# A change to a kernel

A Trainium2 kernel in raw Bass. Each change is traced through the code before it is run; then its result is given, and at the end why.

## The inputs

The reference program's inputs, by name, type and shape:

~~~text
x: float32 [8, 256, 256]
ctx_1024: float32 [8, 256, 256]
mask_SxS2_bk1: bool [256, 256]
L0_attn_Wq: float32 [256, 256]
L0_attn_Wk: float32 [256, 256]
L0_attn_Wv: float32 [256, 256]
L0_attn_Wg: float32 [256, 256]
L0_attn_bg: float32 [256]
L0_attn_Wo: float32 [256, 256]
L0_attn_bo: float32 [256]
L0_attn_ln_gamma: float32 [256]
L0_attn_ln_beta: float32 [256]
L0_xattn_Wq: float32 [256, 256]
L0_xattn_bq: float32 [256]
L0_xattn_Wk: float32 [256, 256]
L0_xattn_bk: float32 [256]
L0_xattn_Wv: float32 [256, 256]
L0_xattn_bv: float32 [256]
L0_xattn_Wo: float32 [256, 256]
L0_xattn_bo: float32 [256]
L0_ffn_router_w: float32 [256, 8]
L0_ffn_router_b: float32 [8]
L0_ffn_w1: float32 [8, 256, 2048]
L0_ffn_b1: float32 [8, 2048]
L0_ffn_w2: float32 [8, 1024, 256]
L0_ffn_b2: float32 [8, 256]
L1_attn_Wq: float32 [256, 1024]
L1_attn_Wk: float32 [256, 1024]
L1_attn_Wv: float32 [256, 1024]
L1_attn_Wo: float32 [1024, 256]
L1_attn_bo: float32 [256]
L1_xattn_w_q: float32 [256, 256]
L1_xattn_b_q: float32 [256]
L1_xattn_w_k: float32 [256, 256]
L1_xattn_b_k: float32 [256]
L1_xattn_w_v: float32 [256, 256]
L1_xattn_b_v: float32 [256]
L1_xattn_w_o: float32 [256, 256]
L1_xattn_b_o: float32 [256]
L1_ffn_router_w: float32 [256, 8]
L1_ffn_gate_proj: float32 [8, 256, 704]
L1_ffn_up_proj: float32 [8, 256, 704]
L1_ffn_down_proj: float32 [8, 704, 256]
~~~

## The kernel

This version passes the check below. Parts that the changes do not touch are left out, as marked.

~~~python
import concourse.bass as bass
from concourse import mybir
from contextlib import ExitStack
F32 = mybir.dt.float32
F32R = mybir.dt.float32r
BF16 = mybir.dt.bfloat16
U32 = mybir.dt.uint32
I32 = mybir.dt.int32
U8 = mybir.dt.uint8
ALU = mybir.AluOpType
ACT = mybir.ActivationFunctionType
AXX = mybir.AxisListType.X
ds = bass.ds
P = 128
BATCH = 8
SEQ = 256
DM = 256
TT = SEQ // P
DT = DM // P
TILES = BATCH * TT
HEADS = 16
# ... lines 22 to 25 left out
def await_ge(eng, sem, value):
    if not (isinstance(value, int) and value <= 0):
        eng.wait_ge(sem, value)
# ... lines 29 to 39 left out
    def sb(self, name, shape, dt=F32):
        return self.ctx.enter_context(self.nc.sbuf_tensor(f"{self.name}_{name}", shape, dt))
    def bank(self, name):
        return self.ctx.enter_context(self.nc.psum_tensor(f"{self.name}_{name}", [P, BANK], F32))
    def sem(self, name):
        s = self.nc.alloc_semaphore(f"{self.name}_{name}")
        Scope.taken.append(s)
        return s
# ... lines 48 to 58 left out
def raw_weights(nc, ctx, name, w, dh):
    DI = HEADS * dh
# ... lines 61 to 64 left out
    if dh == 16:
        wo_v = w["wo"].rearrange("(t h d) n -> h d t n", h=P // 32, d=dh)
        loads += [(wo[32 * i + dh * part:32 * i + dh * part + dh, :, :], wo_v[i])
                  for i in range(P // 32) for part in range(2)]
    else:
        loads += [(wo[:, :, :], w["wo"].rearrange("(k p) n -> p k n", p=P))]
    return raws + [wo], loads
def load_ahead(sp, loads, arrived):
    for dst, src in loads:
        sp.dma_start(dst, src).then_inc(arrived, 16)
    if loads:
        sp.wait_ge(arrived, 16 * len(loads))
def split_weights(nc, name, weights, raws, loads):
    with ExitStack() as ctx:
        sc = Scope(nc, ctx, name + "w")
        s_hi, s_lo, s_load = sc.sem("high"), sc.sem("low"), sc.sem("load")
        def flat(t):
            return t[:, :, :].rearrange("p a b -> p (a b)")
        block = ctx.enter_context(nc.Block())
        @block.sync
        def _(sp):
            load_ahead(sp, loads, s_load)
        @block.scalar
        def _(act):
            for (hi, _), raw in zip(weights, raws):
                act.activation(flat(hi), flat(raw), ACT.Copy).then_inc(s_hi, 1)
        @block.vector
        def _(dve):
            for n, ((hi, lo), raw) in enumerate(zip(weights, raws)):
                dve.wait_ge(s_hi, n + 1)
                dve.tensor_tensor(flat(lo), flat(raw), flat(hi), ALU.subtract).then_inc(s_lo, 1)
            dve.wait_ge(s_lo, len(weights))
def retention_layer(nc, name, x, consts, w, next_loads):
    dh = 16
    HPT = P // dh
    KH = 4
    ROWS = KH * dh
    VROWS = 2 * dh
    PTW = 3 * P
    RING = 4
    PRING = 8
    ident = consts["ident"]
    USES = [("hT", 0, "dve", 3), ("q", 0, "dve", 5), ("k", 0, "dve", 7), ("v", 0, "act", 10), ("g", 0, "dve", 12)]
    PER = {"hT": 1, "q": 1, "k": 1, "v": 2, "g": 1}
    NF = len(USES)
    BACK_STEPS = 15
    ORDER = [8 * tile + hd for tile in range(2) for hd in (0, 4, 2, 6, 1, 5, 3, 7)]
    K_HI, K_LO = (9, 11, 12, 13), (10, 12, 13, 14)
    def emptied(b, j):
        e = USES[j][2]
        per = sum(PER[u[0]] for u in USES if u[2] == e)
        return e, b * per + sum(PER[u[0]] for u in USES[:j + 1] if u[2] == e)
    with ExitStack() as ctx:
        sc = Scope(nc, ctx, name)
        sb, bank, sem = sc.sb, sc.bank, sc.sem
        raws = [sb(f"{n}_raw", [P, DT, DM]) for n in ("wq", "wk", "wv", "wg")]
        split = [[sb(f"{n}_{part}", [P, DT, DM], F32R) for part in ("hi", "lo")] for n in ("wq", "wk", "wv", "wg")]
        wq, wk, wv, wg = split
        wo = sb("wo", [P, DT, DM])
        bo = sb("bo", [P, DM])
        bg = sb("bg", [P, DM])
        lng = sb("lng", [P, DM])
        lnb = sb("lnb", [P, DM])
        qdec = sb("qdec", [P, DT, SEQ])
        kdec = sb("kdec", [P, DT, SEQ])
        Q_all = sb("Q_all", [P, DT, SEQ])
        K_all = sb("K_all", [P, DT, SEQ])
        keep = sb("keep", [P, PTW])
        stats = sb("stats", [P, TT, 6])
        mv = sb("mv", [P, TT, 2])
        vareps = sb("vareps", [P, TT])
        rstd = sb("rstd", [P, TT])
        h = sb("h", [P, TT, DM])
        hT = [sb(f"hT_{part}", [P, DT, SEQ], F32R) for part in ("hi", "lo")]
        QT, KT = ([[sb(f"{t}{n}_{part}", shape, F32R) for part in ("hi", "lo")] for n in range(2)]
                  for t, shape in (("QT", [P, DT, SEQ]), ("KT", [P, KH, DT, SEQ])))
        V = [sb(f"V{n}", [P, TT, HEADS, VROWS]) for n in range(2)]
# ... lines 142 to 148 stand in the diff
        vareps2 = sb("vareps2", [P, TT])
        rstd2 = sb("rstd2", [P, TT])
        Y = sb("Y", [P, TT, DM])
        YT = sb("YT", [P, DT, SEQ])
        SCO = [bank(f"SCO{n}") for n in range(RING)]
        O = [bank(f"O{n}") for n in range(2)]
        FB = bank("FB")
        BB = bank("BB")
        s_load = sem("load")
        s_xload = [sem(f"xload{n}") for n in range(2)]
        s_ahead = sem("ahead")
        s_stats = sem("stats")
        s_tick = sem("tick")
        s_mom = sem("moments")
        s_veps = sem("vareps")
        s_rstd = sem("rstd")
        s_h = sem("h")
        s_xb = sem("xb")
        s_ff = sem("front_filled")
        s_fa = sem("front_act")
        s_fd = sem("front_dve")
        s_whi = sem("weights_hi")
        s_wlo = sem("weights_lo")
        s_fhi = sem("hT_hi")
        s_qhi = sem("q_hi")
        s_qlo = sem("q_lo")
        s_khi = sem("k_hi")
        s_klo = sem("k_lo")
        s_th = sem("tanh")
# ... lines 178 to 183 stand in the diff
        s_ot = sem("o_transposed")
        s_st2 = sem("stats2")
        s_mom2 = sem("moments2")
        s_veps2 = sem("vareps2")
        s_rstd2 = sem("rstd2")
        s_y1 = sem("y_normed")
        s_y2 = sem("y_scaled")
        s_y3 = sem("y_shifted")
        s_y4 = sem("y_gated")
        s_yt = sem("y_transposed")
        s_ya = sem("yT")
        s_out = sem("outproj")
        s_x = sem("xdone")
        loads = [(t[:, :, :], w[n].rearrange("(k p) n -> p k n", p=P))
                 for t, n in zip(raws + [wo], ("wq", "wk", "wv", "wg", "wo"))]
        loads += [(t[:, :], w[n].unsqueeze(0).broadcast_to([P, DM]))
                  for t, n in ((bo, "bo"), (bg, "bg"), (lng, "gamma"), (lnb, "beta"))]
        loads += [(qdec[:, :, :], w["qdec"]), (kdec[:, :, :], w["kdec"]), (keep[:, :], w["keep"])]
        loads += [(consts["ident"][:, :], w["ident"]), (consts["mhalf"][:, :], w["mhalf"]),
                  (consts["parity"][:, :], w["parity"]), (consts["ln_eps"][:, :], w["ln_eps"]), (consts["ret_eps"][:, :], w["ret_eps"])]
        LOADED = 16 * len(loads)
        x_v = w["x"].rearrange("b (t p) n -> p (b t) n", p=P)
        block = ctx.enter_context(nc.Block())
        @block.sync
        def _(sp):
            sp.dma_start(x[:, 0:TT, :], x_v[:, 0:TT, :]).then_inc(s_xload[0], 16)
            for dst, src in loads:
                sp.dma_start(dst, src).then_inc(s_load, 16)
            sp.dma_start(x[:, TT:, :], x_v[:, TT:, :]).then_inc(s_xload[1], 16)
            load_ahead(sp, next_loads, s_ahead)
        @block.gpsimd
        def _(pool):
            pool.wait_ge(s_load, LOADED)
            def front(b):
                pool.wait_ge(s_mom, b * 2 + 2)
                pool.tensor_tensor(vareps[:, :], mv[:, :, 1], consts["ln_eps"][:, 0:TT], ALU.add).then_inc(s_veps, 1)
                pool.wait_ge(s_veps, b + 1)
                pool.tensor_tensor(rstd[:, :], vareps[:, :], consts["mhalf"][:, 0:TT], ALU.pow).then_inc(s_rstd, 1)
                pool.wait_ge(s_h, b * 2 + 2)
                for t in range(TT):
                    xt = x[:, ds(b * 2 + t, 1), :].rearrange("p a n -> p (a n)")
                    pool.tensor_tensor(xt, xt, bo[:, :], ALU.add).then_inc(s_xb, 1)
            def back_norm(b):
                pool.wait_ge(s_mom2, b * 2 + 2)
                pool.tensor_tensor(vareps2[:, :], mv2[:, :, 1], consts["ret_eps"][:, 0:TT], ALU.add).then_inc(s_veps2, 1)
                pool.wait_ge(s_veps2, b + 1)
                pool.tensor_tensor(rstd2[:, :], vareps2[:, :], consts["mhalf"][:, 0:TT], ALU.pow).then_inc(s_rstd2, 1)
            def back_affine(b):
                for t in range(TT):
                    pool.wait_ge(s_y1, b * 2 + t + 2)
                    pool.tensor_tensor(Y[:, t, :], Y[:, t, :], lng[:, :], ALU.mult).then_inc(s_y2, 1)
                for t in range(TT):
                    pool.wait_ge(s_y2, b * 2 + t + 1)
                    pool.tensor_tensor(Y[:, t, :], Y[:, t, :], lnb[:, :], ALU.add).then_inc(s_y3, 1)
            def q_low(b, par):
                pool.wait_ge(s_qhi, b + 1)
                pool.tensor_tensor(QT[par][1][:, :, :], Q_all[:, :, :], QT[par][0][:, :, :], ALU.subtract).then_inc(s_qlo, 1)
            def step(s, par, front_, heads, back):
                if front_:
                    front(s + 1)
                if back:
                    back_norm(s - 1)
                    back_affine(s - 1)
                if front_:
                    q_low(s + 1, 1 - par)
            front(0)
            q_low(0, 0)
            seq_steps(pool, step)
        @block.vector
        def _(dve):
            dve.sem_inc(s_x, 1)
            dve.sem_inc(s_y1, 1)
            for n in range(2):
                for e in range(2):
                    vz = V[n][:, :, :, :].rearrange("p t (g e) d -> p (t g) e d", e=2)
                    dve.memset(vz[:, :, e, dh * (1 - e):dh * (2 - e)], 0.0).then_inc(s_setup, 1)
            dve.wait_ge(s_xload[0], 16)
            def front(k, b, par):
                if k == 0:
                    for t in range(TT):
                        dve.bn_stats(stats[:, t, :], x[:, ds(b * 2 + t, 1), :].rearrange("p a n -> p (a n)"))\
                           .then_inc(s_stats, 1)
                    dve.wait_ge(s_stats, b * 2 + 2)
                    dve.sem_inc(s_tick, 1)
                    for t in range(TT):
                        dve.bn_aggr(mv[:, t, :], stats[:, t, :]).then_inc(s_mom, 1)
                if k == 2:
                    dve.wait_ge(s_rstd, b + 1)
                    await_ge(dve, s_ff, (b - 1) * NF + 1)
                    for t in range(TT):
                        dve.tensor_scalar(h[:, t, :], x[:, ds(b * 2 + t, 1), :].rearrange("p a n -> p (a n)"),
                                          mv[:, t, 0:1], rstd[:, t:t + 1], ALU.subtract, ALU.mult).then_inc(s_h, 1)
                for j, (kind, n, e, slot) in enumerate(USES):
                    if e != "dve" or k != slot + 1:
                        continue
                    if kind == "hT":
                        dve.wait_ge(s_fhi, b + 1)
                        hi, lo = (c[:, :, :].rearrange("p a b -> p (a b)") for c in hT)
                        dve.tensor_tensor(lo, FB[:, :], hi, ALU.subtract).then_inc(s_fd, 1)
                        continue
                    dve.wait_ge(s_ff, b * NF + j + 1)
                    if kind == "q":
                        await_ge(dve, s_qlo, b)
                        dve.tensor_tensor(Q_all[:, :, :].rearrange("p a b -> p (a b)"), FB[:, :],
                                          qdec[:, :, :].rearrange("p a b -> p (a b)"), ALU.mult).then_inc(s_fd, 1)
                    if kind == "k":
                        await_ge(dve, s_klo, b * KH)
                        dve.tensor_tensor(K_all[:, :, :].rearrange("p a b -> p (a b)"), FB[:, :],
                                          kdec[:, :, :].rearrange("p a b -> p (a b)"), ALU.mult).then_inc(s_fd, 1)
                    if kind == "g":
                        dve.tensor_tensor(gate[:, :, :], FB[:, :].rearrange("p (t n) -> p t n", t=TT),
                                          bg[:, :].unsqueeze(1).broadcast_to([P, TT, DM]), ALU.add).then_inc(s_fd, 1)
                if k in K_LO:
                    e = K_LO.index(k)
                    dve.wait_ge(s_khi, b * KH + (e + 1))
                    hi, lo = (c[:, e, :, :] for c in KT[par])
                    dve.scalar_tensor_tensor(lo, K_all[:, :, :], consts["parity"][:, e:e + 1], hi, ALU.mult, ALU.subtract)\
                       .then_inc(s_klo, 1)
                if k == 15:
                    dve.wait_ge(s_th, b + 1)
                    dve.scalar_tensor_tensor(swish2[par][:, :, :], th[:, :, :], 1.0, gate[:, :, :], ALU.add, ALU.mult)\
                       .then_inc(s_sw, 1)
            def back_part(k, b, par):
                if k == 3:
                    dve.wait_ge(s_ot, b + 2)
                    for t in range(TT):
                        dve.bn_stats(stats2[:, t, :], BB[:, t * DM:(t + 1) * DM]).then_inc(s_st2, 1)
                    dve.wait_ge(s_st2, b * 2 + 2)
                    dve.sem_inc(s_tick, 1)
                    for t in range(TT):
                        dve.bn_aggr(mv2[:, t, :], stats2[:, t, :]).then_inc(s_mom2, 1)
                if k == 6:
                    dve.wait_ge(s_rstd2, b + 1)
                    for t in range(TT):
                        dve.tensor_scalar(Y[:, t, :], BB[:, t * DM:(t + 1) * DM], mv2[:, t, 0:1], rstd2[:, t:t + 1],
                                          ALU.subtract, ALU.mult).then_inc(s_y1, 1)
                if k == 9:
                    dve.wait_ge(s_sw, b + 1)
                    for t in range(TT):
                        dve.wait_ge(s_y3, b * 2 + t + 1)
                        dve.scalar_tensor_tensor(Y[:, t, :], Y[:, t, :], 0.5, swish2[par][:, t, :], ALU.mult, ALU.mult)\
                           .then_inc(s_y4, 1)
                if k == 14:
                    dve.wait_ge(s_out, b + 2)
                    dve.wait_ge(s_xb, b * 2 + 2)
                    xs = x[:, ds(b * 2, 2), :].rearrange("p a n -> p (a n)")
                    dve.tensor_tensor(xs, BB[:, :], xs, ALU.add).then_inc(s_x, 1)
            def step(s, par, front_, heads, back):
                for k in range(HEADS if heads else BACK_STEPS):
                    g = s * HEADS + k
                    if front_:
                        front(k, s + 1, 1 - par)
# ... lines 336 to 343 stand in the diff
                if k == 3:
                    dve.wait_ge(s_load, LOADED)
                    for n in range(4):
                        dve.wait_ge(s_whi, n + 1)
                        dve.tensor_tensor(split[n][1][:, :, :], raws[n][:, :, :], split[n][0][:, :, :], ALU.subtract)\
                           .then_inc(s_wlo, 1)
                front(k, 0, 0)
            dve.wait_ge(s_xload[1], 16)
            seq_steps(dve, step)
            dve.wait_ge(s_x, BATCH + 1)
        @block.scalar
        def _(act):
            def front(k, b, par):
                for j, (kind, n, e, slot) in enumerate(USES):
                    if not (e == "act" or kind == "hT") or slot != k:
                        continue
                    act.wait_ge(s_ff, b * NF + j + 1)
                    if kind == "hT":
                        act.activation(hT[0][:, :, :].rearrange("p a b -> p (a b)"), FB[:, :], ACT.Copy).then_inc(s_fhi, 1)
                    else:
                        for e in range(2):
                            dst = V[par][:, :, :, :].rearrange("p t (g e) d -> p (t g) e d", e=2)[:, :, e, dh * e:dh * (e + 1)]
                            src = FB[:, :].rearrange("p (g e d) -> p g e d", e=2, d=dh)[:, :, e, :]
                            act.activation(dst, src, ACT.Copy).then_inc(s_fa, 1)
                if k == 7:
                    act.wait_ge(s_fd, emptied(b, 1)[1])
                    act.activation(QT[par][0][:, :, :].rearrange("p a b -> p (a b)"),
                                   Q_all[:, :, :].rearrange("p a b -> p (a b)"), ACT.Copy).then_inc(s_qhi, 1)
                if k in K_HI:
                    e = K_HI.index(k)
                    act.wait_ge(s_fd, emptied(b, 2)[1])
                    act.activation(KT[par][0][:, e, :, :].rearrange("p a b -> p (a b)"),
                                   K_all[:, :, :].rearrange("p a b -> p (a b)"), ACT.Copy,
                                   scale=consts["parity"][:, e:e + 1]).then_inc(s_khi, 1)
                if k == 14:
                    act.wait_ge(s_fd, emptied(b, NF - 1)[1])
                    await_ge(act, s_sw, b)
                    act.activation(th[:, :, :], gate[:, :, :], ACT.Tanh, scale=0.5).then_inc(s_th, 1)
            def back_part(k, b, par):
                if k == 1:
                    act.wait_ge(s_av, b * HEADS + HEADS)
                    act.wait_ge(s_ot, b + 1)
                    act.activation(OT[:, :, :].rearrange("p a b -> p (a b)"), O[par][:, :], ACT.Copy).then_inc(s_oe, 1)
                if k == 11:
                    act.wait_ge(s_yt, b + 1)
                    act.wait_ge(s_out, b + 1)
# ... lines 390 to 395 stand in the diff
                        front(k, s + 1, 1 - par)
            act.wait_ge(s_load, LOADED)
            for raw, (hi, _) in zip(raws, split):
                act.activation(hi[:, :, :].rearrange("p a b -> p (a b)"), raw[:, :, :].rearrange("p a b -> p (a b)"),
                               ACT.Copy).then_inc(s_whi, 1)
            for k in range(HEADS):
                front(k, 0, 0)
            seq_steps(act, step)
        @block.tensor
        def _(pe):
            pe.sem_inc(s_out, 1)
            pe.sem_inc(s_ot, 1)
            pe.wait_ge(s_setup, 4)
            pe.wait_ge(s_load, LOADED)
            pe.wait_ge(s_wlo, 4)
            def front(k, b, par):
                for j, (kind, n, _, slot) in enumerate(USES):
                    if slot != k:
                        continue
                    if j == 0:
                        e, v = emptied(b - 1, NF - 1)
                        pe.wait_ge(s_h, b * 2 + 2)
                    else:
                        e, v = emptied(b, j - 1)
                    await_ge(pe, s_fa if e == "act" else s_fd, v)
                    if kind == "hT":
                        for d in range(DT):
                            for t in range(TT):
                                c = d * SEQ + t * P
                                last = pe.transpose(FB[:, c:c + P], h[:, t, d * P:(d + 1) * P], ident[:, :])
                    if kind in ("q", "k"):
                        wt = wq if kind == "q" else wk
                        for i in range(2):
                            for kk in range(DT):
                                last = products(pe, FB[:, i * SEQ:(i + 1) * SEQ], [c[:, kk, i * P:(i + 1) * P] for c in wt],
                                                [c[:, kk, :] for c in hT], start=(kk == 0), stop=(kk == DT - 1))
                    if kind in ("v", "g"):
                        wt = wv if kind == "v" else wg
                        for t in range(TT):
                            for kk in range(DT):
                                last = products(pe, FB[:, t * DM:(t + 1) * DM], [c[:, kk, t * P:(t + 1) * P] for c in hT],
                                                [c[:, kk, :] for c in wt], start=(kk == 0), stop=(kk == DT - 1))
                    last.then_inc(s_ff, 1)
            def scores(s, k, par):
                g = s * HEADS + k
                if k == 0:
# ... lines 442 to 448 stand in the diff
                    for first, ks, qs in ((True, Kh, Ql), (False, Kl, Qh), (False, Kh, Qh)):
                        for i in (k, k + 1):
                            hd = ORDER[i]
                            tile, r, e = hd // HPT, ROWS * ((hd % HPT) // KH), hd % KH
                            last = pe.matmul(SCO[i % RING][:, st * SEQ:st * SEQ + SEQ - st * P],
                                             ks[r:r + ROWS, e, tile, st * P:(st + 1) * P],
                                             qs[r:r + ROWS, tile, st * P:SEQ], start=first,
# ... lines 456 to 462 stand in the diff
                    for i in range(k, k + 4):
                        hd = ORDER[i]
                        r, c = VROWS * ((hd % HPT) // 2), hd // HPT * SEQ
                        last = pe.matmul(O[par][r:r + VROWS, c + st * P:c + SEQ], V[par][:, st, hd, :],
                                         PT[i % PRING][:, st * SEQ:st * SEQ + SEQ - st * P],
                                         start=(st == 0 and hd % 2 == 0), stop=(st == TT - 1 and hd % 2 == 1),
                                         skip_group_check=True)
                last.then_inc(s_av, 4)
            def back_part(k, b, par):
                if k == 2:
                    pe.wait_ge(s_oe, b + 1)
                    pe.wait_ge(s_x, b + 1)
                    for t in range(TT):
                        for d in range(DT):
                            last = pe.transpose(BB[:, t * DM + d * P:t * DM + (d + 1) * P], OT[:, d, t * P:(t + 1) * P],
                                                ident[:, :])
                    last.then_inc(s_ot, 1)
                if k == 11:
                    pe.wait_ge(s_y4, b * 2 + 2)
                    for d in range(DT):
                        for t in range(TT):
                            c = d * SEQ + t * P
                            last = pe.transpose(BB[:, c:c + P], Y[:, t, d * P:(d + 1) * P], ident[:, :])
                    last.then_inc(s_yt, 1)
                if k == 13:
                    pe.wait_ge(s_ya, b + 1)
                    for t in range(TT):
                        for kk in range(DT):
                            last = pe.matmul(BB[:, t * DM:(t + 1) * DM], YT[:, kk, t * P:(t + 1) * P], wo[:, kk, :],
                                             start=(kk == 0), stop=(kk == DT - 1))
                    last.then_inc(s_out, 1)
            def step(s, par, front_, heads, back):
                for k in range(HEADS if heads else BACK_STEPS):
                    g = s * HEADS + k
                    if heads and k % 2 == 0:
                        scores(s, k, par)
                    if heads and k >= 5 and k % 4 == 1:
                        av(s, g - 5, k - 5, par)
                    if k == 1 and back:
                        av(s - 1, g - 5, k + HEADS - 5, 1 - par)
                    if front_:
                        front(k, s + 1, 1 - par)
                    if back:
                        back_part(k, s - 1, 1 - par)
            for k in range(HEADS):
                front(k, 0, 0)
            seq_steps(pe, step)
def expert_layer(nc, name, x, consts, w, top, hidden, next_loads, out=None):
    E = 8
    ROWS = BATCH * SEQ
    GR = SEQ
    GROUPS = (top * ROWS - E) // GR + E
    MORE = GROUPS - E
    SLOTS = GROUPS * GR
    MOST = ROWS // GR
    KT = top * TILES
    COLS = 2 if top == 1 else 5
    OHR = 4
    glu_bias = "b1" in w
    MT = [(m * P, min(P, hidden - m * P)) for m in range((hidden + P - 1) // P)]
    NM = len(MT)
    WHOLE = hidden // P
    REST = hidden - WHOLE * P
    LEAD = 3
    ident = consts["ident"]
    h_rows = nc.dram_tensor(f"{name}_h", (ROWS, DM), F32).ap()
    y_rows = nc.dram_tensor(f"{name}_y", (ROWS + SLOTS, DM), F32).ap()
    with ExitStack() as ctx:
        sc = Scope(nc, ctx, name)
        sb, bank, sem = sc.sb, sc.bank, sc.sem
        WU = [sb(f"WU{n}", [P, 2 * DT, hidden]) for n in range(2)]
        WD = [sb(f"WD{n}", [P, NM, DM]) for n in range(2)]
        WU_hi, WU_lo = (sb(f"WU_{part}", [P, 2 * DT, hidden], F32R) for part in ("hi", "lo"))
        WD_hi, WD_lo = (sb(f"WD_{part}", [P, NM, DM], F32R) for part in ("hi", "lo"))
        if glu_bias:
            B1 = [sb(f"B1{n}", [P, 2 * NM]) for n in range(2)]
            B2 = [sb(f"B2{n}", [P, DM]) for n in range(2)]
# ... lines 540 to 556 left out
        after = sb("after", [P, 1])
# ... lines 558 to 656 left out
        if "router_b" in w:
            loads += [(rbias[:, :], w["router_b"].unsqueeze(0).broadcast_to([P, E]))]
# ... lines 659 to 669 left out
        def _(sp):
            def load(g):
# ... lines 672 to 692 left out
                if glu_bias:
# ... lines 694 to 696 left out
                    sp.dma_start(B2[n][:, :], w["b2"][ds(e, 1), :].broadcast_to([P, DM])).then_inc(s_b[n], 16)
# ... lines 698 to 727 left out
        def _(pool):
# ... lines 729 to 752 left out
            pool.tensor_tensor(rhs[:, 1, :, :], in_group[:, :, :],
                               tile_no[:, :, :].rearrange("p k t -> p (k t)").unsqueeze(2).broadcast_to([P, KT, GROUPS]),
                               ALU.mult).then_inc(s_c1, 1)
# ... lines 756 to 768 left out
        def _(pe):
# ... lines 770 to 797 left out
            W = TILES * E
# ... lines 799 to 814 left out
            def x_transposes(g):
                n = g % 2
                pe.wait_ge(s_xr[n], 32 * (g // 2 + 1))
                await_ge(pe, s_xl, g)
# ... lines 819 to 823 left out
            def up(g, m):
# ... lines 825 to 830 left out
                await_ge(pe, s_hd, f - 3)
# ... lines 832 to 841 left out
            def down(f):
# ... lines 843 to 847 left out
                if m == 0:
                    await_ge(pe, s_ye, g - 1)
# ... lines 850 to 869 left out
        def _(act):
            for u in range(BATCH):
                act.wait_ge(s_tr, u + 1)
                act.activation(HT[u % 2][:, :, :].rearrange("p d s -> p (d s)"), TB[u % 2][:, :], ACT.Copy).then_inc(s_tc, 1)
            def split(f):
# ... lines 875 to 878 left out
                await_ge(act, s_dn, f - (NM - 1))
                act.activation(WU_hi[:, :, c:c + size], WU[n][:, :, c:c + size], ACT.Copy).then_inc(s_wuh, 1)
                act.activation(WD_hi[0:size, m, :], WD[n][0:size, m, :], ACT.Copy).then_inc(s_wdh, 1)
            def x_copy(g):
                act.wait_ge(s_xt, g + 1)
                act.activation(XT_hi[g % 2][:, :, :].rearrange("p a b -> p (a b)"), XB[:, :], ACT.Copy).then_inc(s_xh, 1)
# ... lines 885 to 889 left out
            act.activation(rhs[:, 0, :, :].rearrange("p t g -> p (t g)"), in_group[:, :, :].rearrange("p t g -> p (t g)"),
                           ACT.Copy, scale=after1[:, :]).then_inc(s_c0, 1)
# ... lines 892 to 894 left out
            for g in range(GROUPS):
                if glu_bias:
                    act.wait_ge(s_b[g % 2], 32 * (g // 2 + 1))
                for m in range(NM):
# ... lines 899 to 907 left out
                    act.activation(H_hi[f % 4][0:size, :], H[f % 2][0:size, :], ACT.Copy).then_inc(s_hh, 1)
# ... lines 909 to 911 left out
        def _(dve):
# ... lines 913 to 917 left out
            def h_of(u):
# ... lines 919 to 922 left out
                for t in range(TT):
                    T = 2 * u + t
                    dve.tensor_scalar(HR[u % 4][:, t, :], x[:, T, :], mv[:, T, 0:1], rstd[:, T:T + 1], ALU.subtract, ALU.mult)\
# ... lines 926 to 939 left out
            dve.tensor_scalar(at[:, :], after[:, :], -1.0, float(P - 1), ALU.mult, ALU.add)
            step(dve.tensor_scalar(after1[:, :], after[:, :], 1.0, None, ALU.add))
            dve.scalar_tensor_tensor(rows256[:, :].rearrange("p (a b) -> p a b", b=32),
                                     iota[:, 0:8].unsqueeze(2).broadcast_to([P, 8, 32]), 32.0,
                                     iota[:, :].unsqueeze(1).broadcast_to([P, 8, 32]), ALU.mult, ALU.add)
            for k in range(top):
                dve.tensor_scalar(tile_no[:, k, :], iota[:, 0:TILES], float(TILES * k), None, ALU.add)
            step(dve.tensor_scalar(iota_gr[:, :], iota[:, :], float(GR), None, ALU.mult))
# ... lines 948 to 952 left out
            if "router_b" in w:
                step(dve.tensor_tensor(logits[:, :, :], lg, rbias[:, :].unsqueeze(1).broadcast_to([P, TILES, E]), ALU.add))
# ... lines 955 to 963 left out
            io = iota[:, 0:E].unsqueeze(1).broadcast_to([P, TILES, E])
            for k in range(top):
                last = dve.tensor_tensor(one_hot[:, k, :, :], io, best_f[:, :, k:k + 1].broadcast_to([P, TILES, E]),
# ... lines 967 to 974 left out
            step(dve.tensor_scalar(counts[:, :], CN[:, 0:E], 1.0 / GR, None, ALU.mult))
            step(dve.tensor_tensor(filled[:, :, :], counts[:, :].unsqueeze(2).broadcast_to([P, E, MOST - 1]),
                                   iota[:, 1:MOST].unsqueeze(1).broadcast_to([P, E, MOST - 1]), ALU.is_gt))
# ... lines 978 to 985 left out
            step(dve.tensor_scalar(shift[:, :], shift[:, :], float(E - 1), float(GR), ALU.add, ALU.mult))
            dve.wait_ge(s_rk, 1)
            rk = RK[:, 0:TILES * E].rearrange("p (t e) -> p t e", e=E)
            dve.tensor_tensor(place[:, :, :], rk, iota_gr[:, 0:E].unsqueeze(1).broadcast_to([P, TILES, E]), ALU.add)
            step(dve.tensor_scalar(beyond[:, :, :], rk, float(GR), None, ALU.is_ge))
            step(dve.tensor_tensor(beyond[:, :, :], beyond[:, :, :], shift[:, :].unsqueeze(1).broadcast_to([P, TILES, E]), ALU.mult))
            step(dve.tensor_tensor(place[:, :, :], place[:, :, :], beyond[:, :, :], ALU.add))
            for k in range(top):
                last = dve.tensor_tensor(picked[:, k, :, :], place[:, :, :], one_hot[:, k, :, :], ALU.mult)
            step(last)
            step(dve.reduce_sum(slot_f[:, :], picked[:, :, :, :].rearrange("p k t e -> p (k t) e"), AXX))
            step(dve.tensor_tensor(reached[:, :, :], slot_f[:, :].unsqueeze(2).broadcast_to([P, KT, GROUPS + 1]),
                                   iota_gr[:, 0:GROUPS + 1].unsqueeze(1).broadcast_to([P, KT, GROUPS + 1]), ALU.is_ge))
# ... lines 999 to 1001 left out
            step(dve.scalar_tensor_tensor(row_f[:, :], full[:, :], float(-GR), slot_f[:, :], ALU.mult, ALU.add))
            if top == 2:
# ... lines 1004 to 1010 left out
                for n in range(3):
                    dve.tensor_tensor(rhs[:, 2 + n, :, :], in_group[:, :, :],
                                      w_part[n][:, :].unsqueeze(2).broadcast_to([P, KT, GROUPS]), ALU.mult).then_inc(s_cw, 1)
# ... lines 1014 to 1021 left out
            step(dve.scalar_tensor_tensor(token[:, :, :], found[:, :, 1, :], float(P), found[:, :, 0, :], ALU.mult, ALU.subtract))
            step(dve.tensor_scalar(token[:, :, :], token[:, :, :], float(P), None, ALU.add))
            if top == 2:
                step(dve.tensor_scalar(target[:, :, :], token[:, :, :], float(ROWS), float(-ROWS), ALU.is_ge, ALU.mult))
                step(dve.tensor_tensor(token[:, :, :], token[:, :, :], target[:, :, :], ALU.add))
            dve.tensor_copy(from_u[:, :, :], token[:, :, :]).then_inc(s_go, 1)
            step(dve.tensor_tensor(target[:, :, :], empty[:, :, :], trash[:, :, :], ALU.mult))
# ... lines 1029 to 1033 left out
            step(dve.tensor_tensor(passed[:, :, :], last_extra[:, :].unsqueeze(1).broadcast_to([P, MORE, E]),
                                   iota[:, 0:MORE].unsqueeze(2).broadcast_to([P, MORE, E]), ALU.is_le))
# ... lines 1036 to 1051 left out
            def y_copy(g):
# ... lines 1053 to 1057 left out
                if glu_bias:
                    dve.tensor_tensor(YS[n][:, :, :], y, B2[n][:, :].unsqueeze(1).broadcast_to([P, TT, DM]),
                                      ALU.add).then_inc(s_ye, 1)
                else:
                    for t in range(TT):
                        last = dve.tensor_scalar(YS[n][:, t, :], y[:, t, :], w_slot[:, t, g:g + 1], None, ALU.mult)
# ... lines 1064 to 1067 left out
            for g in range(GROUPS):
                for m in range(NM):
# ... lines 1070 to 1072 left out
                    await_ge(dve, s_dn, f - 3)
                    a = U[f % 4][0:size, 0:SEQ]
                    if glu_bias:
                        dve.scalar_tensor_tensor(H[f % 2][0:size, :], a, B1[g % 2][0:size, m:m + 1], SG[f % 2][0:size, :],
                                                 ALU.add, ALU.mult).then_inc(s_hd, 1)
                    else:
                        dve.tensor_tensor(H[f % 2][0:size, :], a, SG[f % 2][0:size, :], ALU.mult).then_inc(s_hd, 1)
# ... lines 1080 to 1089 left out
def cross_raws(nc, ctx, name, w, masked):
# ... lines 1091 to 1095 left out
    loads += [(raws["bv"][:, k:k + 1], w["bv"][k * P:(k + 1) * P].unsqueeze(1)) for k in range(DT)]
    loads += [(raws["bo"][:, :], w["bo"].unsqueeze(0).broadcast_to([P, DM]))]
# ... lines 1098 to 1107 left out
def cross_layer(nc, name, x, consts, w, raws, masked):
    HD = 16
    PAIRS = HEADS // 2
    QUADS = HEADS // 4
# ... lines 1112 to 1114 left out
    RING = 4
# ... lines 1116 to 1119 left out
    with ExitStack() as ctx:
        sc = Scope(nc, ctx, name)
        sb, bank, sem = sc.sb, sc.bank, sc.sem
# ... lines 1123 to 1142 left out
        V = [sb(f"V{n}", [P, TT, HEADS, VC]) for n in range(3)]
# ... lines 1144 to 1146 left out
        PT = [sb(f"PT{n}", [P, 2, TT, SEQ]) for n in range(RING)]
        OS = sb("OS", [P, QUADS, SEQ])
        rinv = sb("rinv", [P, TT, HEADS])
# ... lines 1150 to 1184 left out
        s_av, s_oev, s_ot, s_rinv, s_norm = sem("av"), sem("o_out"), sem("o_T"), sem("rinv"), sem("normed")
# ... lines 1186 to 1310 left out
        def _(dve):
# ... lines 1312 to 1316 left out
            def mask_rows():
# ... lines 1318 to 1321 left out
                dve.tensor_scalar(anykey[:, :], allmasked[:, :], -1.0, 1.0, ALU.mult, ALU.add).then_inc(s_anykey, 1)
                dve.wait_ge(s_anykey, 1)
                dve.tensor_copy(anykey_b[:, :, :], anykey[:, :].unsqueeze(2).broadcast_to([P, TT, P])).then_inc(s_anykey, 1)
# ... lines 1325 to 1327 left out
            def mask_setup():
                for t in range(TT):
                    dve.tensor_scalar(masked_f[:, t, :], mask_f[:, t, :], anykey[:, t:t + 1], None, ALU.mult)\
                       .then_inc(s_maskset, 1)
                dve.wait_ge(s_maskset, 2)
                dve.tensor_scalar(maskneg[:, :, :], masked_f[:, :, :], NEG, None, ALU.mult).then_inc(s_maskn, 1)
            def mask_turned():
                dve.wait_ge(s_maskT, 1)
                dve.tensor_scalar(flat(masknegT[:, :, :]), BB[:, :], NEG, None, ALU.mult).then_inc(s_maskn, 1)
            def bias_wide():
                dve.tensor_copy(bvb[:, :, :], raws["bv"][:, :].unsqueeze(2).broadcast_to([P, DT, P])).then_inc(s_bvb, 1)
# ... lines 1339 to 1349 left out
            def ln_out(b):
# ... lines 1351 to 1353 left out
                for t in range(TT):
                    dve.tensor_scalar(h[:, t, :], x[:, 2 * b + t, :], mv[:, t, 0:1], rstd[:, t:t + 1],
                                      ALU.subtract, ALU.mult).then_inc(s_h, 1)
# ... lines 1357 to 1371 left out
            def m_low(b, g):
                dve.wait_ge(s_mhi, 2 * b + g + 1)
                dve.scalar_tensor_tensor(MR[g][:, 1, :], FB[0:8, 0:SEQ], -1.0 if masked else 1.0, MR[g][:, 0, :],
                                         ALU.mult, ALU.subtract).then_inc(s_mlo, 1)
# ... lines 1376 to 1378 left out
            def q_part(b):
                bias = raws["bqk"]
                if masked:
# ... lines 1382 to 1385 left out
                    for kk in range(2):
                        dve.scalar_tensor_tensor(QF[:, kk, :], FB[:, kk * SEQ:(kk + 1) * SEQ], bias[:, 0, kk:kk + 1],
                                                 anykey_r[:, :], ALU.add, ALU.mult).then_inc(s_qf, 1)
# ... lines 1389 to 1393 left out
            def normalise(b, t):
# ... lines 1395 to 1399 left out
                dve.reciprocal(r.unsqueeze(3), o[:, :, :, HD:HD + 1]).then_inc(s_rinv, 1)
                dve.wait_ge(s_rinv, 2 * b + t + 1)
                dve.tensor_tensor(AO[:, t, :].rearrange("p (k a d) -> p a k d", k=2, d=HD), o[:, :, :, 0:HD],
                                  r.unsqueeze(3).broadcast_to([P, PAIRS, 2, HD]), ALU.mult).then_inc(s_norm, 1)
# ... lines 1404 to 1454 left out
        def _(act):
            def weight_high(n):
                wn = WEIGHTS[n]
                act.activation(split_of(wn, wt[wn][0]), by_dim(wn, raws[wn]), ACT.Copy).then_inc(s_whi, 1)
            def context_high(b):
# ... lines 1460 to 1462 left out
                act.activation(flat(cT[b % 2][0][:, :, :]), flat(context[b % 2][:, :, :]), ACT.Copy).then_inc(s_chi, 1)
            def exponent(b, p):
                n = PAIRS * b + p
                act.wait_ge(s_T, n + 1)
                if n >= RING:
                    act.wait_ge(s_av, (n - RING) // 2 + 1)
                act.activation(PT[n % RING][:, :, :, :].rearrange("p k t s -> p (k t s)"), T2[:, :], ACT.Exp, scale=SC)\
                   .then_inc(s_exp, 1)
            def o_out(b, n):
                act.wait_ge(s_av, QUADS * b + 2 * n + 2)
                if b:
                    act.wait_ge(s_ot, 2 * b)
                act.activation(flat(OS[:, 2 * n:2 * n + 2, :]), O[n][:, :], ACT.Copy).then_inc(s_oev, 1)
            def m_high(b, g):
# ... lines 1477 to 1479 left out
                act.activation(MR[g][:, 0, :], FB[0:8, 0:SEQ], ACT.Copy, scale=-1.0 if masked else 1.0).then_inc(s_mhi, 1)
            def k_part(b):
# ... lines 1482 to 1489 left out
                act.activation(K2[:, :, 0, :], KF[:, :, :], ACT.Copy).then_inc(s_khi, 1)
            def hT_high(b):
                act.wait_ge(s_hT, b + 1)
                act.activation(flat(hT[0][:, :, :]), (FB if b else BB)[:, :], ACT.Copy).then_inc(s_hhi, 1)
            def q_high(b):
                if b:
                    act.wait_ge(s_qst, 16 * b)
                if masked:
                    act.wait_ge(s_qf, 2 * b + 2)
                    act.activation(Q2[:, :, 0, :], QF[:, :, :], ACT.Copy).then_inc(s_qhi, 1)
# ... lines 1500 to 1504 left out
            def v_out(b):
                act.wait_ge(s_vp, b + 1)
                act.activation(V[b % 3][:, :, :, 0:HD], FB[:, :].rearrange("p (t h d) -> p t h d", t=TT, d=HD), ACT.Copy)\
                   .then_inc(s_v, 1)
            def ao_high(b):
                act.wait_ge(s_ao, b + 1)
                act.activation(flat(AOT[0][:, :, :]), BB[:, :], ACT.Copy).then_inc(s_ahi, 1)
# ... lines 1512 to 1543 left out
        def _(pe):
# ... lines 1545 to 1601 left out
            def values(b, j):
# ... lines 1603 to 1612 left out
                for st in range(TT):
                    for r in range(4):
                        p, kk = 2 * j + r // 2, r % 2
                        last = pe.matmul(O[j // 2][VC * r:VC * r + VC, j % 2 * SEQ:(j % 2 + 1) * SEQ],
                                         V[b % 3][:, st, 8 * kk + p, :], PT[(PAIRS * b + p) % RING][:, kk, st, :],
                                         start=(st == 0), stop=(st == TT - 1), skip_group_check=True)
                last.then_inc(s_av, 1)
# ... lines 1620 to 1725 left out
def self_raws(nc, ctx, name, w):
    raws = {n: ctx.enter_context(nc.sbuf_tensor(f"{name}_raw_{n}", [P, t, HEADS * 64 * DT // t], F32))
# ... lines 1728 to 1731 left out
    loads += [(raws["bo"][:, :], w["bo"].unsqueeze(0).broadcast_to([P, DM])),
# ... lines 1733 to 1735 left out
def self_layer(nc, name, x, consts, w, raws):
    HD = 64
    HF = HD // 2
    DI = HEADS * HD
    QUADS = BATCH * 4
    W = 3 * P
    RP, RT, RS, RQ = 6, 4, 8, 4
# ... lines 1743 to 1748 left out
    with ExitStack() as ctx:
        sc = Scope(nc, ctx, name)
        sb, bank, sem = sc.sb, sc.bank, sc.sem
# ... lines 1752 to 1771 left out
        V = [sb("V0", [P, TT, HEADS, HD]), raws["wv"][:, :, :].rearrange("p t (h d) -> p t h d", d=HD)]
# ... lines 1773 to 1776 left out
        PT = [sb(f"PT{n}", [P, W]) for n in range(RT)]
        AOT = parts("AOT", [P, DI // P, SEQ])
        S = [bank(f"S{n}") for n in range(4)]
# ... lines 1780 to 1791 left out
        s_tr, s_pt, s_av = sem("turned"), sem("pt"), sem("av")
# ... lines 1793 to 1807 left out
        def _(pool):
# ... lines 1809 to 1825 left out
            def normalise(n):
                pool.wait_ge(s_rc, n + 1)
                for t in range(TT):
                    c = slice(0, P) if t == 0 else slice(P, W)
                    p_ = PR[n % RP][:, c]
                    pool.tensor_tensor(p_, p_, rinv[:, n % RS, t:t + 1].broadcast_to([P, P * (t + 1)]), ALU.mult)\
# ... lines 1832 to 1849 left out
        def _(dve):
            def weight_low(n):
                raw, hi, lo = weight_views(WEIGHTS[n])
                dve.wait_ge(s_whi, n + 1)
                if n < 2:
                    for k in range(2):
                        dve.scalar_tensor_tensor(lo[:, :, k, :], raw[:, :, k, :], SC if n == 0 else 1.0, hi[:, :, k, :],
                                                 ALU.mult, ALU.subtract).then_inc(s_wlo, 1)
                else:
                    dve.tensor_tensor(lo, raw, hi, ALU.subtract).then_inc(s_wlo, 1)
            def tables():
                for t in range(TT):
                    dve.tensor_copy(cos_s[:, t, :, :], raws["cosx"][:, t, 0:HD:2].unsqueeze(1).broadcast_to([P, 4, HF]))\
                       .then_inc(s_tab, 1)
                    for k in range(2):
                        dve.tensor_copy(sin_s[:, k, t, :, :],
                                        raws["sinx"][:, t, HF * (1 - k):HF * (2 - k)].unsqueeze(1).broadcast_to([P, 4, HF]))\
# ... lines 1867 to 1882 left out
            def ln_out(b):
# ... lines 1884 to 1886 left out
                for t in range(TT):
                    dve.tensor_scalar(h[:, t, :], x[:, 2 * b + t, :], mv[:, t, 0:1], rstd[:, t:t + 1],
                                      ALU.subtract, ALU.mult).then_inc(s_h, 1)
# ... lines 1890 to 1892 left out
            def rope(g, which):
# ... lines 1894 to 1898 left out
                dve.tensor_tensor(RA[n % 2][:, :, :], f, cosT[:, :].unsqueeze(1).broadcast_to([P, 2, SEQ]), ALU.mult)\
                   .then_inc(s_rp, 1)
                dve.tensor_tensor(RB[n % 2][:, :, :], f, sinT[:, :, :], ALU.mult).then_inc(s_rp, 1)
# ... lines 1902 to 1953 left out
        def _(act):
            def weight_high(n):
                raw, hi, lo = weight_views(WEIGHTS[n])
                act.activation(hi, raw, ACT.Copy, scale=SC if n == 0 else 1.0).then_inc(s_whi, 1)
            def hT_high(b):
                act.wait_ge(s_hT, b + 1)
                act.activation(flat(hT[0][:, :, :]), FB[:, :], ACT.Copy).then_inc(s_hhi, 1)
# ... lines 1961 to 1969 left out
            def weights_out(n):
                act.wait_ge(s_tr, n + 1)
                if n >= RT:
                    act.wait_ge(s_av, (n - RT) // 2 + 1)
                act.activation(PT[n % RT][:, :], TRP[:, 0:W], ACT.Copy).then_inc(s_pt, 1)
            def outputs_high(g):
                act.wait_ge(s_av, 2 * g + 2)
# ... lines 1977 to 1979 left out
                act.activation(flat(AOT[0][:, 2 * q:2 * q + 2, :]), O[:, :], ACT.Copy).then_inc(s_oh, 1)
            def v_out(b, n):
                act.wait_ge(s_vp, 4 * b + n + 1)
                t, c = n // 2, n % 2
                act.activation(V[b % 2][:, t, 8 * c:8 * c + 8, :], BB[:, :].rearrange("p (h d) -> p h d", d=HD), ACT.Copy)\
# ... lines 1985 to 2005 left out
        def _(pe):
# ... lines 2007 to 2068 left out
            def turn(n):
                pe.wait_ge(s_pn, 2 * n + 2)
                if n:
                    pe.wait_ge(s_pt, n)
# ... lines 2073 to 2075 left out
            def values(g, pair):
                m = 2 * g + pair
                b = g // 4
                pe.wait_ge(s_pt, 2 * m + 2)
# ... lines 2080 to 2083 left out
                for st in range(TT):
                    for e in range(2):
                        n = 2 * m + e
                        o = O[HD * e:HD * e + HD, pair * SEQ + st * P:(pair + 1) * SEQ]
                        last = pe.matmul(o, V[b % 2][:, st, n % HEADS, :], PT[n % RT][:, st * SEQ:st * SEQ + SEQ - st * P],
                                         start=(st == 0), stop=(st == TT - 1), skip_group_check=True)
                last.then_inc(s_av, 1)
# ... lines 2091 to 2131 left out
def build(nc, t, out):
    Scope.taken.clear()
    with ExitStack() as ctx:
# ... lines 2135 to 2141 left out
        ret = {
            "x": t["x"], "wq": t["L0_attn_Wq"], "wk": t["L0_attn_Wk"], "wv": t["L0_attn_Wv"], "wg": t["L0_attn_Wg"],
            "wo": t["L0_attn_Wo"], "bo": t["L0_attn_bo"], "bg": t["L0_attn_bg"], "gamma": t["L0_attn_ln_gamma"],
            "beta": t["L0_attn_ln_beta"], "qdec": t["qdec"], "kdec": t["kdec"], "keep": t["keep"],
# ... lines 2146 to 2184 left out
def kernel(**inputs):
# ... lines 2186 to 2209 left out
    gam = 1.0 - 2.0 ** (-5.0 - np.arange(HEADS, dtype=np.float64))
# ... lines 2211 to 2219 left out
    arrays["keep"] = np.concatenate([tri, np.ones((P, P), np.float32), tri], 1)
# ... lines 2221 to 2231 left out
    arrays["iota"] = np.broadcast_to(np.arange(32, dtype=np.float32), (P, 32)).copy()
# ... lines 2233 to 2238 left out
~~~

## The check

Each version is built for the chip and then run in the instruction-level simulator with its race detector on. The run must end, and the outputs must be finite and agree with the reference within bounds. A version can fail by a data race, a semaphore race, a deadlock, NaN or inf, wrong values, a read of memory that it has not written, or a refusal by the build. The simulator fills memory that was never written with NaN and refuses most reads of bytes that still belong to an earlier tile.

## Change 1, to the kernel above

~~~diff
--- before.py
+++ after.py
@@ -142,7 +142,7 @@
         gate = sb("gate", [P, TT, DM])
         th = sb("th", [P, TT, DM])
         swish2 = [sb(f"swish2_{n}", [P, TT, DM]) for n in range(2)]
-        PT = [sb(f"PT{n}", [P, PTW]) for n in range(PRING)]
+        PT = [sb(f"PT{n}", [P, TT * SEQ]) for n in range(PRING)]
         OT = sb("OT", [P, DT, SEQ])
         stats2 = sb("stats2", [P, TT, 6])
         mv2 = sb("mv2", [P, TT, 2])
@@ -178,6 +178,7 @@
         s_sw = sem("swish")
         s_sc = sem("scores")
         s_pt = sem("pt")
+        s_pm = sem("pt_unmasked")
         s_av = sem("av")
         s_setup = sem("setup")
         s_oe = sem("oevac")
@@ -336,8 +337,9 @@
                     if heads:
                         dve.wait_ge(s_sc, g + 1)
                         await_ge(dve, s_av, s * HEADS + 4 * ((k - PRING) // 4 + 1))
-                        dve.tensor_tensor(PT[k % PRING][:, :], SCO[k % RING][:, 0:PTW], keep[:, :], ALU.mult)\
-                           .then_inc(s_pt, 1)
+                        dve.tensor_tensor(PT[k % PRING][:, :].rearrange("p (a b) -> p a b", b=SEQ)[:, :, 0:P],
+                                          SCO[k % RING][:, :].rearrange("p (a b) -> p a b", b=SEQ)[:, :, 0:P],
+                                          keep[:, 0:P].unsqueeze(1).broadcast_to([P, TT, P]), ALU.mult).then_inc(s_pt, 1)
                     if back:
                         back_part(k, s - 1, 1 - par)
             for k in range(HEADS):
@@ -390,6 +392,10 @@
                     act.activation(YT[:, :, :].rearrange("p a b -> p (a b)"), BB[:, :], ACT.Copy).then_inc(s_ya, 1)
             def step(s, par, front_, heads, back):
                 for k in range(HEADS if heads else BACK_STEPS):
+                    if heads:
+                        act.wait_ge(s_pt, s * HEADS + k + 1)
+                        await_ge(act, s_av, s * HEADS + 4 * ((k - PRING) // 4 + 1))
+                        act.activation(PT[k % PRING][:, P:SEQ], SCO[k % RING][:, P:SEQ], ACT.Copy).then_inc(s_pm, 1)
                     if back:
                         back_part(k, s - 1, 1 - par)
                     if front_:
@@ -442,7 +448,7 @@
                     pe.wait_ge(s_fa, emptied(s, 3)[1])
                     pe.wait_ge(s_qlo, s + 1)
                     pe.wait_ge(s_klo, s * KH + KH)
-                await_ge(pe, s_pt, g - RING + 2)
+                await_ge(pe, s_pm, g - RING + 2)
                 Kh, Kl = KT[par]
                 Qh, Ql = QT[par]
                 for st in range(TT):
@@ -456,7 +462,7 @@
                                              stop=(ks is Kh and qs is Qh))
                 last.then_inc(s_sc, 2)
             def av(s, g, k, par):
-                pe.wait_ge(s_pt, g + 4)
+                pe.wait_ge(s_pm, g + 4)
                 if k == 0:
                     await_ge(pe, s_oe, s - 1)
                 for st in range(TT):
~~~

### Trace

1. The hunks in order.
   - `PT` goes from `[P, PTW]` (384 fp32) to `[P, TT * SEQ]` (512 fp32), eight tiles.
   - A new semaphore `s_pm` is added.
   - The DVE mask becomes a two-block multiply over columns 0:128 and 256:384 of `SCO` and `PT`, with `keep[:, 0:P]` broadcast.
   - ACT gains at each head slot a wait on `s_pt`, a wait on `s_av`, and a copy of columns 128:256 from `SCO[k % RING]` to `PT[k % PRING]`, raising `s_pm`.
   - PE `scores` waits on `s_pm` instead of `s_pt`.
   - PE `av` waits on `s_pm` instead of `s_pt`.

2. Space. Growth is 8 * 128 * 4 = 4096 bytes per partition. The printed tensors of the layer, large ones first: raws 8192, splits 16384, `KT` 32768, `PT` now 16384, `QT` 8192, `V` 8192, and `wo`, biases, decays, `Q_all`, `K_all`, `keep`, `h`, `hT`, `gate`, `th`, `swish2`, `OT`, `Y`, `YT` together 36352. That is 126464 bytes plus a few hundred. `x` adds 16 * 256 * 4 = 16384, giving about 143 KB. The Trainium skill's SBUF page gives roughly 208 KiB usable. The tensors behind `next_loads` and the constants are allocated in lines left out, so the full total cannot be formed, but about 70 KB stands free of the printed part.

3. Do the columns still cover what `av` reads? `av` reads `PT[...][:, st * SEQ:st * SEQ + SEQ - st * P]`: 0:256 for st=0, 256:384 for st=1. DVE writes a=0 as 0:128 and a=1 as 256:384. ACT writes `P:SEQ` = 128:256. The union is 0:384. Columns 384:512 are never written and never read.

4. Does the DVE read unwritten PSUM? PE writes `SCO[:, st * SEQ:st * SEQ + SEQ - st * P]`, so 0:256 and 256:384. The new view takes `[:, :, 0:P]`, stopping at 384. ACT's source 128:256 lies in the st=0 product. The view `b=SEQ` needs a 512-column bank; `FB[:, :]` is rearranged with t=TT and DM=256 in the same way, so `BANK` is 512.

5. Values. `arrays["keep"] = np.concatenate([tri, np.ones((P, P)), tri], 1)`. The first 128 columns are `tri`, the third 128 are `tri`, and the middle is ones. Multiplying both diagonal blocks by `keep[:, 0:P]` and copying the middle gives the old product. Copy into an fp32 tile keeps the fp32 value.

6. Operand legality. The DVE instruction has one PSUM input (`SCO`) and one SBUF input (`keep`), shapes [128, 2, 128] on all three; the PSUM page allows at most one PSUM tensor input, and this has one. ACT reads PSUM and writes SBUF, all fp32, unit step. Both are permitted.

7. `s_pt` now: DVE raises it once per head and ACT waits for `s * HEADS + k + 1`. For s=0, k=0 it is 1; for s=3, k=7 it is 56. DVE issues masks in head order, so the count identifies the mask. Only DVE increments it. `s_pm` is raised only by ACT, once per head in head order, with the same numbering.

8. Can PE overwrite a score bank too early? `scores` at slot g writes banks g%4 and (g+1)%4 after `s_pm >= g - 2`, so heads up to g-3 have been copied. Bank g%4 last held head g-4, bank (g+1)%4 head g-3. For g=4 the wait is 2: heads 0 and 1, banks 0 and 1. The ACT copy of a head follows its `s_pt` wait, so DVE's read has finished too. The dropped direct wait on `s_pt` is carried transitively. For s=1, k=0 the wait is 14, covering heads 12 and 13, banks 0 and 1.

9. Bank conflict between ACT and DVE? The PSUM page says even two reads on one bank and quadrant collide. ACT reads bank k%4 only after the DVE mask of head k completed. DVE returns to that bank at head k+4, which needs `s_sc`, which needs PE's write, which needs `s_pm` past head k. In between DVE uses other banks. ACT's other PSUM reads are of `FB`, `O` and `BB`, banks whose code is unchanged. No overlap.

10. `PT` reuse. ACT waits `s_av >= s * HEADS + 4 * ((k - PRING) // 4 + 1)`. k=0, s=0: -4, skipped. k=8, s=0: 4, so heads 0..3 are consumed and PT[0] is free. k=15: (7//4+1)*4 = 8, heads 4..7, PT[7] free. s=1, k=0: 12, the group 8..11 of step 0, which used PT[0..3]. s=1, k=4: 16, the group 12..15. ACT's overwrite is ordered. DVE's overwrite at head k+8 waits on the same `s_av`, and that `av` waited on `s_pm`, so even the interleaved bytes of ACT are ordered against it.

11. `av` reads group g..g+3 after `s_pm >= g + 4`. First: k=5, group 0, value 4. Last of a step: slot 1 of the next, with g-5 = 16s-4, value 16s. DVE's blocks are ordered through each ACT copy's own `s_pt` wait.

12. Does the extra work on ACT's queue close a cycle? ACT at slot k now starts with the copy, needing DVE's mask k, which needs DVE `front(k)` and everything DVE did before. The waits DVE takes from ACT in `front`: `s_fhi` at slot 4 from ACT slot 3; `s_khi` at 10, 12, 13, 14 from ACT 9, 11, 12, 13; `s_th` at 15 from ACT 14. Each producer is at least one slot earlier, so no copy k sits before its own need.

13. DVE `back_part`, which precedes mask k+1: slot 3 needs `s_ot` from PE slot 2, which needs `s_oe` from ACT slot 1, ahead of ACT's copy 2. Slot 14 needs `s_out` from PE slot 13, which needs `s_ya` from ACT slot 11. Slots 6 and 9 need Pool, whose `back_norm` and `back_affine` precede its `q_low` and do not wait on the current `s_qhi`. Closed.

14. PE against ACT. `scores` at 12 needs heads up to 9 copied, while ACT at 11 waits for `s_yt` from PE slot 11, issued before `scores` 12. `av` at k=13 needs `s_pm` through head 11, and copy 11 is ahead of ACT's slot-11 `back_part`. ACT's `s_av` need at copy 8 is met by PE's `av` at k=5, which needs copies 0..3 only. ACT slot 1 waits `s_av >= b * HEADS + HEADS`, from the PE `av` at k=1, needing copies of the previous step only. PE `front` at 12 needs `s_fa` from ACT slot 10, which needs PE slot 10. Every edge goes to an earlier slot, or forward within one slot. No cycle.

15. The final step without heads issues neither copy nor mask (`if heads`), and its leftover `av` needs `s_pm` = 16s, already produced. `seq_steps` is left out; the new waits have the forms DVE and PE already hand it.

16. Weighing: no fault found. The riskiest new access is ACT's read of `SCO[k % RING][:, P:SEQ]` beside PE and DVE; `act.wait_ge(s_pt, s * HEADS + k + 1)` and `await_ge(pe, s_pm, g - RING + 2)` close it. The remaining doubt is the unprinted share of SBUF. The forecast is that the version passes.

Verdict before the run: it passes the check (chance of passing: 90 in 100).

### Result

The version passed the check. It also gave the right result on a Trainium2 chip.

## Why change 1 passed

A near version failed with a data race:

~~~text
PsumBankConflict: PSUM bank conflict (core 0): DVE READ(ret_SCO0) and the earlier Activation READ(ret_SCO0) both use PSUM bank 0, partitions 0-31, and nothing orders them: the earlier instruction is Activation instruction #14 and engine DVE is only synchronized with Activation instructions through #13.
Prior Instruction I-879 : ACT Activation wait:S[ret_scores]>=1 out=[dt.float32@ret_PT0_set+128:[[512, 128], [1, 128]]] in=[dt.float32@ret_SCO0_set+128:[[512, 128], [1, 128]], 0, 1, 0] func=ActivationFunctionType.Copy  update:S[ret_pt_unmasked]++1
[cut]
~~~

From that version to this one:

~~~diff
--- before.py
+++ after.py
@@ -394,5 +394,5 @@
                 for k in range(HEADS if heads else BACK_STEPS):
                     if heads:
-                        act.wait_ge(s_sc, s * HEADS + k + 1)
+                        act.wait_ge(s_pt, s * HEADS + k + 1)
                         await_ge(act, s_av, s * HEADS + 4 * ((k - PRING) // 4 + 1))
                         act.activation(PT[k % PRING][:, P:SEQ], SCO[k % RING][:, P:SEQ], ACT.Copy).then_inc(s_pm, 1)
@@ -449,5 +449,4 @@
                     pe.wait_ge(s_qlo, s + 1)
                     pe.wait_ge(s_klo, s * KH + KH)
-                await_ge(pe, s_pt, g - RING + 2)
                 await_ge(pe, s_pm, g - RING + 2)
                 Kh, Kl = KT[par]
@@ -464,5 +463,4 @@
                 last.then_inc(s_sc, 2)
             def av(s, g, k, par):
-                pe.wait_ge(s_pt, g + 4)
                 pe.wait_ge(s_pm, g + 4)
                 if k == 0:
~~~

The riskiest place is a score bank that two engines now read. DVE reads columns 0:128 and 256:384 of `SCO[k % RING]`, and ACT reads `P:SEQ`. The columns are disjoint, but the bank and quadrants are the same. The PSUM skill page counts that as a collision, read against read included.

`act.wait_ge(s_pt, s * HEADS + k + 1)` puts ACT's read after DVE's completed mask of the same head. DVE returns to the bank at head k+4. Its `s_sc` wait then needs a PE write that `await_ge(pe, s_pm, g - RING + 2)` holds until ACT has copied head k. Since each `s_pm` follows its `s_pt`, the same wait also covers DVE's read, and in `av` one `s_pm` wait covers both writers of `PT`.

The near version had `act.wait_ge(s_sc, s * HEADS + k + 1)`, so both engines started on PE's signal alone. The message names the pair: ACT's copy I-879, waiting for `ret_scores` at 1, and a DVE read of `ret_SCO0`. DVE was synchronized with Activation only through #13. By count, four weight copies and nine `front` activations come before the first head copy, which makes it #14. The rule is in both the message and the skill page.

The trace in hindsight. The forecast was right. Step 9 decided it: it asked whether ACT and DVE can share a bank and closed this with the `s_pt` wait and the `s_pm` chain. Step 8 supplied the PE half, and steps 12 to 14 showed that the serial order closes no cycle. The recount gives 126464 bytes in step 2, waits of 2 and 14 in step 8, and waits of 4, 8, 12 and 16 in step 10. Step 2 left the SBUF total open, step 4 inferred a 512-column bank from the views of `FB`, and step 15 rested on the left-out `seq_steps`. The pass settles all three for this build.

To carry over. When one PSUM evacuation is split between ACT and DVE, check that the two reads of the same bank and quadrant are ordered even where their columns are disjoint, and that what PE waits for before it writes the bank again implies both reads are done.
